# A change to a kernel

A Trainium2 kernel in raw Bass. Each change is traced through the code before it is run; then its result is given, and at the end why.

## The inputs

From the reference program:

~~~python
kernel_name = 'mk_recurrent_d1_jaxref_r8_5989d0'
_drawn_inputs = setup_inputs
def setup_inputs(seed: int=0):
    np.random.seed(seed)
    _w = jnp.asarray
    def _L0_attn_setup():
        import jax, jax.numpy as jnp
        import numpy as np
        import math
        B, S, DM = (1, 256, 512)
        H, HKV, HD = (32, 8, 128)
        EPS = 1e-06
        NEG_INF = -1e+30
        def _alibi_slopes(n_heads: int) -> np.ndarray:
            start = 2 ** (-2 ** (-(math.log2(n_heads) - 3)))
            return np.array([start * start ** i for i in range(n_heads)], dtype=np.float32)
        def _rmsnorm(t, w):
            tf = t.astype(jnp.float32)
            inv = jax.lax.rsqrt(jnp.mean(tf * tf, axis=-1, keepdims=True) + EPS)
            return (tf * inv * w).astype(t.dtype)
        key = jax.random.key(seed)
        ks = jax.random.split(key, 5)
        std = 0.02
        return {'x': jax.random.normal(ks[0], (B, S, DM), dtype=jnp.float32), 'Wq': jax.random.normal(ks[1], (H * HD, DM), dtype=jnp.float32) * std, 'Wk': jax.random.normal(ks[2], (HKV * HD, DM), dtype=jnp.float32) * std, 'Wv': jax.random.normal(ks[3], (HKV * HD, DM), dtype=jnp.float32) * std, 'Wo': jax.random.normal(ks[4], (H * HD, DM), dtype=jnp.float32).T * (std / math.sqrt(2 * 32)), 'q_norm_w': jnp.ones((HD,), dtype=jnp.float32), 'k_norm_w': jnp.ones((HD,), dtype=jnp.float32)}
    _L0_attn_in = _L0_attn_setup()
    def _L0_ffn_setup():
        import jax, jax.numpy as jnp
        import numpy as np
        ALPHA = 32
        R = 16
        SCALING = ALPHA / R
        key = jax.random.key(seed)
        k1, k2, k3, k4 = jax.random.split(key, 4)
        B_, S, D = (4, 256, 512)
        H, r, O = (8, R, 512)
        x = jax.random.normal(k1, (B_, S, D), dtype=jnp.float32)
        A = jax.random.normal(k2, (H, r, D), dtype=jnp.float32) * 0.02
        Bm = jax.random.normal(k3, (H, O, r), dtype=jnp.float32) * 0.02
        Wr = jax.random.normal(k4, (H, D), dtype=jnp.float32) * 0.02
        br = jnp.zeros((H,), dtype=jnp.float32)
        return {'x': x, 'A': A, 'B': Bm, 'Wr': Wr, 'br': br}
    _L0_ffn_in = _L0_ffn_setup()
    _d = {'L0_attn_x': _L0_attn_in['x'], 'L0_attn_Wq': _L0_attn_in['Wq'], 'L0_attn_Wk': _L0_attn_in['Wk'], 'L0_attn_Wv': _L0_attn_in['Wv'], 'L0_attn_Wo': _L0_attn_in['Wo'], 'L0_attn_q_norm_w': _L0_attn_in['q_norm_w'], 'L0_attn_k_norm_w': _L0_attn_in['k_norm_w'], 'L0_ffn_A': _L0_ffn_in['A'], 'L0_ffn_B': _L0_ffn_in['B'], 'L0_ffn_Wr': _L0_ffn_in['Wr'], 'L0_ffn_br': _L0_ffn_in['br']}
    _x0 = _d['L0_attn_x']
    _d['L0_attn_x'] = jax.random.normal(jax.random.fold_in(jax.random.key(seed), 1), (2, 512, 512), dtype=_x0.dtype)
    del _x0
    return _d
def setup_inputs(seed=0):
    import zlib
    import numpy as np
    out = dict(_drawn_inputs(seed))
    spreads = {'L0_attn_q_norm_w': (1.0, 0.6), 'L0_attn_k_norm_w': (1.0, 0.6), 'L0_ffn_br': (0.0, 0.8)}
    factors = {'L0_attn_Wq': 8.0,
     'L0_attn_Wk': 8.0,
     'L0_attn_Wv': 8.0,
     'L0_attn_Wo': 8.0,
     'L0_ffn_A': 8.0,
     'L0_ffn_B': 8.0,
     'L0_ffn_Wr': 8.0}
    for name, (base, spread) in spreads.items():
        noise = np.random.default_rng([zlib.crc32(name.encode()), seed]).standard_normal(out[name].shape)
        drawn = base * np.exp(spread * noise) if base else spread * noise
        out[name] = jnp.asarray(drawn.astype(out[name].dtype))
    for name, factor in factors.items():
        out[name] = (out[name] * factor).astype(out[name].dtype)
    return out
~~~

## The kernel

This version passes the check below. Parts that the changes do not touch are left out, as marked.

~~~python
from contextlib import ExitStack
import numpy as np
import concourse.bass as bass
from concourse import mybir
F32 = mybir.dt.float32
F32R = mybir.dt.float32r
ALU = mybir.AluOpType
ACT = mybir.ActivationFunctionType
AX = mybir.AxisListType
P = 128
BATCH, SEQ, DM = 2, 512, 512
HEADS, GROUPS, HD = 32, 8, 128
HPG = HEADS // GROUPS
QB = SEQ // P
BLOCKS = BATCH * QB
UNITS = GROUPS * BLOCKS
KC = DM // P
QW = HPG * HD
NORMED = HPG + 1
QK = NORMED * HD
QKV = QK + HD
# ... lines 22 to 29 left out
BY_PE = BLOCKS - 2
SILU_SLOT = 4
# ... lines 32 to 38 stand in the diff
C_FACTOR = C_SLOPE + HEADS
C_END = C_FACTOR + GROUPS * NORMED
def constants():
# ... lines 42 to 45 left out
    c[:, C_IDENT:C_DIST] = np.eye(P)
    d = np.arange(P)[:, None] + (SEQ - P) - np.arange(SEQ)[None, :]
    c[:, C_DIST:C_SLOPE] = np.where(d < 0, MASKED, d)
    c[:, C_SLOPE:C_FACTOR] = slopes
    f = np.full((GROUPS, NORMED), math.sqrt(HD))
    f[:, :HPG] = -1.0 / slopes.astype(np.float64).reshape(GROUPS, HPG)
    c[:, C_FACTOR:] = f.reshape(1, -1)
    return c
def counter(per_unit):
    n = len(per_unit)
    def value(g, t, e):
        return g * sum(per_unit) + (t // n) * sum(per_unit) + sum(per_unit[:t % n]) + e
    return value
ONE = counter([1] * BLOCKS)
TWO = counter([2] * BLOCKS)
# ... lines 61 to 68 stand in the diff
def keys_of(t):
    return t % QB + 1
def build(nc, x, wqkv, wo, aw, bt, br, qkw, consts, y):
    with ExitStack() as ctx:
        def sb(name, shape, dt=F32):
            return ctx.enter_context(nc.sbuf_tensor(name, [P, *shape], dt))
        def psum(name, shape):
            return ctx.enter_context(nc.psum_tensor(name, [P, *shape], F32))
        def sem(name):
            return ctx.enter_context(nc.semaphore(name))
        cst = sb("cst", [C_END])
        ident = cst[:, C_IDENT:C_DIST]
        qkw_sb = sb("qkw_sb", [2])
        br_sb = sb("br_sb", [EXPERTS])
        x_sb = sb("x_sb", [BLOCKS, DM])
        xt_hi, xt_lo = (sb(f"xt_{p}", [KC, BLOCKS * P], F32R) for p in ("hi", "lo"))
        w_raw = sb("w_raw", [KC, QKV])
        w_hi, w_lo = (sb(f"w_{p}", [KC, QKV], F32R) for p in ("hi", "lo"))
# ... lines 87 to 89 left out
        qk_norm = sb("qk_norm", [NORMED, HD])
# ... lines 91 to 93 left out
        k_hi, k_lo = (sb(f"k_{p}", [BATCH, SEQ], F32R) for p in ("hi", "lo"))
        v_hi, v_lo = (sb(f"v_{p}", [BATCH, QB, HD], F32R) for p in ("hi", "lo"))
        probs = sb("probs", [HPG, SEQ])
        squared = sb("squared", [QUADS, 2, QB * HPG // 2 * QUAD])
        turning = nc.dram_tensor("turning", (2, QUADS, P, SEQ), F32, kind="Internal").ap()
        moved = [x_sb[:, n * QB:(n + 1) * QB, :].rearrange("p q (s n) -> p q s n", s=2) for n in range(2)]
        pt_hi, pt_lo = (sb(f"pt_{p}", [QB, HPG * P], F32R) for p in ("hi", "lo"))
        bt_hi, bt_lo = pt_hi[:, QB - 1, :], pt_lo[:, QB - 1, :]
# ... lines 102 to 122 left out
        low = probs[:, 0:2, 2 * P:4 * P].rearrange("p a (s l) -> p a s l", s=2)
# ... lines 124 to 126 left out
        lt_hi = pt_hi[:, 2, :].rearrange("p (a s n) -> p a s n", a=2, s=2)
        lt_lo = pt_lo[:, 2, :].rearrange("p (a s n) -> p a s n", a=2, s=2)
        bt_raw = gate[:, BLOCKS - 1, :]
        late_probs = squared[:, :, :, :].rearrange("p k s n -> p k (s n)")
# ... lines 131 to 144 stand in the diff
        low_ps = [b[:, :].rearrange("p (s n) -> p s n", s=2) for b in ffn_ps]
        lt_ps = [score_ps[:, b, 0:2 * P].rearrange("p (s n) -> p s n", s=2) for b in (0, 0, 0, 1)]
# ... lines 147 to 151 left out
        w_first = [sem(f"w_first{c}") for c in range(KC)]
# ... lines 153 to 165 left out
        xt_lo_done = sem("xt_lo_done")
# ... lines 167 to 176 left out
        lt_lo_done = sem("lt_lo_done")
# ... lines 178 to 187 left out
        qkv_ready = sem("qkv_ready")
        squares_ready = sem("squares_ready")
# ... lines 190 to 194 left out
        v_lo_ready = sem("v_lo_ready")
        qk_turned = sem("qk_turned")
        qk_hi_ready = sem("qk_hi_ready")
        k_full_ready = sem("k_full_ready")
        qk_lo_ready = sem("qk_lo_ready")
        scores_ready = sem("scores_ready")
        scores_taken = sem("scores_taken")
        biased_ready = sem("biased_ready")
# ... lines 203 to 209 left out
        pt_hi_ready = sem("pt_hi_ready")
        pt_lo_by_pool = sem("pt_lo_by_pool")
        pt_lo_by_dve = sem("pt_lo_by_dve")
# ... lines 213 to 216 left out
        acc_ready = sem("acc_ready")
# ... lines 218 to 223 left out
        def pipeline(eng, slot):
            with eng.Fori(0, GROUPS - 1) as g:
                for t in range(3, BLOCKS + 3):
                    slot(g, t, GROUPS)
            for t in range(3, BY_PE):
                slot(GROUPS - 1, t, 1)
        def here(t, left):
            return 0 <= t < BLOCKS * left
# ... lines 232 to 238 stand in the diff
            return moved[t % 2][:, :, :, j * P // 2:(j + 1) * P // 2]
        def by_quad(part, j):
            return part[:, j, :].rearrange("p (a s n) -> p a s n", a=QUADS, s=2)
# ... lines 242 to 248 left out
        def _(sp):
            def load_x(t):
                sp.dma_start(x_sb[:, t, :], x[t * P:(t + 1) * P, :]).then_inc(x_loaded[t], 16)
            def load_w(c):
                sp.dma_start(w_raw[:, c, :], wqkv[0:1, :, c * QKV:(c + 1) * QKV].rearrange("a p n -> p (a n)")).then_inc(w_first[c], 16)
            load_x(0)
            load_w(0)
            sp.dma_start(ident, consts[:, C_IDENT:C_DIST]).then_inc(ident_loaded, 16)
            load_x(1)
            for c in range(1, KC):
                load_w(c)
            load_x(2)
            sp.dma_start(aw_raw, aw.rearrange("p (c n) -> p c n", c=KC)).then_inc(ffn_loaded, 16)
            sp.dma_start(cst[:, C_DIST:C_END], consts[:, C_DIST:C_END]).then_inc(small_loaded, 16)
# ... lines 263 to 270 left out
            def move_probs(g, t):
                i, to = t % QB, moved[t % 2]
# ... lines 273 to 282 left out
            def next_w(g, chunks):
                sp.wait_ge(w_lo_done, g * KC + KC)
                for c in chunks:
                    sp.dma_start(w_raw[:, c, :], wqkv[bass.ds(g + 1, 1), :, c * QKV:(c + 1) * QKV].rearrange("a p n -> p (a n)")).then_inc(w_loaded, 16)
# ... lines 287 to 290 left out
            def slot(g, t, left):
                if here(t, left):
# ... lines 293 to 297 left out
                if left == 1 and t == 3:
                    sp.wait_ge(w_lo_done, GROUPS * KC)
                    sp.dma_start(w_raw[:, :, :].rearrange("p c n -> p (c n)").rearrange("p (t n) -> p t n", n=DM),
                                 x[0:(BLOCKS - 2) * P, :].rearrange("(t p) n -> p t n", p=P)).then_inc(x_again, 16)
                    sp.wait_ge(wo_lo_done, GROUPS * HPG)
# ... lines 303 to 317 left out
        def _(pool):
            nc.gpsimd.memset(minus_half[:, :], -0.5).then_inc(half_set, 1)
            nc.gpsimd.memset(squares[:, :, HD:HD + 1], HD * RMS_EPS).then_inc(eps_set, 1)
            nc.gpsimd.memset(acc[:, :, :], 0.0).then_inc(acc_ready, 1)
# ... lines 322 to 325 left out
            def split_w(group, chunks=range(KC)):
                for c in chunks:
                    pool.wait_ge(w_hi_done, group * KC + (c + 1))
                    nc.gpsimd.tensor_tensor(w_lo[:, c, :], w_raw[:, c, :], w_hi[:, c, :].bitcast(F32),
                                            ALU.subtract).then_inc(w_lo_done, 1)
            def split_wo(group, heads):
                for h in heads:
                    pool.wait_ge(wo_hi_done, group * HPG + (h + 1))
                    nc.gpsimd.tensor_tensor(wo_lo[:, h, :], wo_raw[:, h, :], wo_hi[:, h, :].bitcast(F32),
                                            ALU.subtract).then_inc(wo_lo_done, 1)
            def inverse_rms(g, u):
                pool.wait_ge(sums_ready, ONE(g, u, 1))
                nc.gpsimd.tensor_tensor(inv_rms[:, :], sums[:, :], minus_half[:, 0:NORMED],
                                        ALU.pow).then_inc(inv_rms_ready, 1)
                pool.wait_ge(inv_rms_ready, ONE(g, u, 1))
                pool.wait_ge(factor_set, g + (u // BLOCKS + 1))
# ... lines 342 to 351 stand in the diff
                pool.wait_ge(gated_ready, m + 1)
                nc.gpsimd.tensor_tensor(acc[:, m, :], acc[:, m, :], x_late[m], ALU.add).then_inc(y_ready, 1)
# ... lines 354 to 358 left out
            def slot(g, t, left):
                w_due = t % BLOCKS in (5, 6) and here(t - t % BLOCKS + BLOCKS, left)
                if here(t + 1, left):
                    inverse_rms(g, t + 1)
                if w_due and t % BLOCKS == 6:
                    split_w(g + 1, range(EARLY_W, KC))
                if t % BLOCKS == 2 and here(t, left) and t > 2:
                    split_wo(g + t // BLOCKS, range(0, HPG))
                if here(t - 1, left):
# ... lines 368 to 370 left out
            def end(g):
                inverse_rms(g, BLOCKS - 1)
                turned_lo(g, BY_PE - 1)
# ... lines 374 to 394 left out
            slot(0, 2, GROUPS)
            pipeline(pool, slot)
            end(GROUPS - 1)
        @block.scalar
        def _(act):
            def split_w(group, chunks):
                if 0 in chunks:
                    act.wait_ge(w_loaded, group * 16 * KC)
# ... lines 403 to 412 left out
                for h in heads:
                    nc.scalar.activation(wo_hi[:, h, :], wo_raw[:, h, :], ACT.Copy).then_inc(wo_hi_done, 1)
# ... lines 415 to 421 stand in the diff
                for b in range(2):
                    nc.scalar.activation(route[:, b, :], logits[:, b, :], ACT.Exp, bias=logit_max[:, b:b + 1], scale=-1.0,
# ... lines 424 to 432 left out
            def exponentials(g, t, heads):
                n = keys_of(t) * P
                for h in heads:
                    act.wait_ge(biased_ready, PER_HEAD(g, t, h + 1))
                    nc.scalar.activation(probs[:, h, 0:n], probs[:, h, 0:n], ACT.Exp, bias=neg_max[:, h:h + 1],
                                         scale=-1.0, accum_out=total[:, h:h + 1]).then_inc(exp_ready, 1)
            def normalize_probs(g, t, heads, to=probs):
                n = keys_of(t) * P
                act.wait_ge(recip_ready, TWO(g, t, heads[0] // 2 + 1))
                for h in heads:
                    nc.scalar.activation(to[:, h, 0:n], probs[:, h, 0:n], ACT.Copy,
                                         scale=recip[:, h:h + 1]).then_inc(probs_ready, 1)
# ... lines 445 to 453 stand in the diff
                if ui == 0:
                    nc.scalar.activation(k_full[:, :], k_ps, ACT.Copy, scale=qkw_sb[:, 1:2]).then_inc(k_full_ready, 1)
                nc.scalar.activation(k_hi[:, b, ui * P:(ui + 1) * P], k_ps, ACT.Copy, scale=qkw_sb[:, 1:2]).then_inc(qk_hi_ready, 1)
            def square_qk(g, u):
                act.wait_ge(qkv_ready, ONE(g, u, 1))
                nc.scalar.activation(squares[:, :, 0:HD], qkv_flat[:, 0:QK].rearrange("p (h d) -> p h d", h=NORMED),
                                     ACT.Square).then_inc(squares_ready, 1)
            def value_hi(g, u):
                nc.scalar.activation(v_hi[:, u // QB % BATCH, u % QB, :], v_ps, ACT.Copy).then_inc(v_hi_ready, 1)
            def moved_hi(g, t):
                act.wait_ge(probs_moved, MOVED(g, t, 32))
                if t > 0:
                    act.wait_ge(mix_ready, ONE(g, t, 0))
                for j in range(t % QB + 1):
                    nc.scalar.activation(by_quad(pt_hi, j), moved_block(t, j), ACT.Copy).then_inc(pt_hi_ready, 1)
            def turned_hi(t, n):
                act.wait_ge(probs_turned, last_turns(t) + n + 1)
                if n == 0:
                    act.wait_ge(mix_ready, ONE(GROUPS - 1, t, 0))
                nc.scalar.activation(pt_hi[:, n, :], turn_bank(n), ACT.Copy).then_inc(pt_hi_ready, 1)
            def slot(g, t, left):
                w_due = t % BLOCKS in (5, 6) and here(t - t % BLOCKS + BLOCKS, left)
                wo_due = t % BLOCKS == 2 and here(t, left) and t > 2
                if here(t + 1, left):
                    square_qk(g, t + 1)
# ... lines 479 to 492 stand in the diff
                if here(t, left):
                    normalize_probs(g, t, range(2, HPG))
                if w_due and t % BLOCKS == 6:
# ... lines 496 to 505 stand in the diff
                    gates()
            def end(g):
# ... lines 508 to 510 left out
                exponentials(g, before, range(0, 2))
                moved_hi(g, before - 1)
                for pair in range(2):
                    act.wait_ge(probs_written[pair], WRITTEN(g, before, 0))
                normalize_probs(g, before, range(0, 2), late_probs)
# ... lines 516 to 522 stand in the diff
                normalize_probs(g, last, range(0, 2))
                for n in range(keys_of(before)):
                    turned_hi(before, n)
                exponentials(g, last, range(2, HPG))
                normalize_probs(g, last, range(2, HPG))
                mixed_hi(g, before, 1)
                for n in range(keys_of(last)):
# ... lines 530 to 533 left out
            split_first_w(range(1, KC))
# ... lines 535 to 549 left out
            turned_qk_hi(0, 0)
# ... lines 551 to 553 left out
            exponentials(0, 0, range(0, 2))
            keep_gate_in(0)
            exponentials(0, 0, range(2, HPG))
            normalize_probs(0, 0, range(0, 2))
            turned_qk_hi(0, 1)
# ... lines 559 to 569 left out
            exponentials(0, 1, range(0, 2))
            route_exp(3)
            exponentials(0, 1, range(2, HPG))
            normalize_probs(0, 1, range(0, 2))
            turned_qk_hi(0, 2)
# ... lines 575 to 582 left out
            moved_hi(0, 0)
            slot(0, 2, GROUPS)
            pipeline(act, slot)
            end(GROUPS - 1)
        @block.vector
        def _(dve):
            nc.vector.memset(aw_hi[:, 0, :].bitcast(F32), 0.0).then_inc(aw_zeroed, 1)
            nc.vector.memset(aw_hi[:, 1:KC, :].bitcast(F32), 0.0).then_inc(aw_zeroed, 1)
            nc.vector.memset(aw_lo.bitcast(F32), 0.0).then_inc(aw_zeroed, 1)
            def moments_of(t):
                dve.wait_ge(x_loaded[t], 16)
                nc.vector.bn_stats(bn[:, t, :], x_sb[:, t, :]).then_inc(bn_done, 1)
# ... lines 595 to 598 left out
            def normalize_x(t):
                dve.wait_ge(rstd_done, t + 1)
                nc.vector.tensor_scalar(x_sb[:, t, :], x_sb[:, t, :], moments[:, t, 0:1], rstd[:, t:t + 1],
                                        ALU.subtract, ALU.mult).then_inc(xn_done, 1)
            def split_first_w(c):
                dve.wait_ge(w_hi_done, c + 1)
                dve.wait_ge(w_lo_done, c)
                nc.vector.tensor_tensor(w_lo[:, c, :], w_raw[:, c, :], w_hi[:, c, :].bitcast(F32),
                                        ALU.subtract).then_inc(w_lo_done, 1)
# ... lines 608 to 614 stand in the diff
                for b in range(2):
                    nc.vector.tensor_tensor_reduce(logits[:, b, :], low_ps[p % 2][:, b, LOW:LOW + EXPERTS], br_sb[:, :],
# ... lines 617 to 627 left out
            def turned_low_lo(p):
                dve.wait_ge(lt_hi_done, p + 1)
                nc.vector.tensor_tensor(lt_lo[:, p % 2, :, :], lt_ps[p], lt_hi[:, p % 2, :, :].bitcast(F32),
                                        ALU.subtract).then_inc(lt_lo_done, 1)
            def set_slope(g, t):
                if t > 0:
                    dve.wait_ge(biased_ready, PER_HEAD(g, t, 0))
                col = (g + t // BLOCKS) * HPG
                nc.vector.tensor_copy(slope[:, :], cst[:, bass.ds(col + C_SLOPE, HPG)]).then_inc(slope_set, 1)
                dve.wait_ge(slope_set, g + (t // BLOCKS + 1))
            def set_factor(g, u):
                if u > 0:
                    dve.wait_ge(inv_ready, ONE(g, u, 0))
                col = (g + u // BLOCKS) * NORMED
                nc.vector.tensor_copy(factor[:, :], cst[:, bass.ds(col + C_FACTOR, NORMED)]).then_inc(factor_set, 1)
            def bias(g, t, h, at_end=False):
                n = keys_of(t) * P
                dve.wait_ge(scores_ready, PER_HEAD(g, t, h + 1))
                if t > 0 and h % 2 == 0 and not at_end:
# ... lines 647 to 653 stand in the diff
                nc.vector.reciprocal(recip[:, h:h + 2], total[:, h:h + 2]).then_inc(recip_ready, 1)
            def square_probs(g, t, h):
                n = keys_of(t) * P
                dve.wait_ge(probs_ready, PER_HEAD(g, t, h + 2))
# ... lines 658 to 671 stand in the diff
                                                   op0=ALU.mult, op1=ALU.subtract).then_inc(qk_lo_ready, 1)
                dve.wait_ge(qk_hi_ready, TWO(g, u, 2))
                nc.vector.scalar_tensor_tensor(out=k_lo[:, b, ks], in0=k_ps, scalar=qkw_sb[:, 1:2], in1=k_hi[:, b, ks].bitcast(F32),
                                               op0=ALU.mult, op1=ALU.subtract).then_inc(qk_lo_ready, 1)
            def mixed_lo(g, u, left):
                dve.wait_ge(o_hi_ready, ONE(g, u, 1))
                nc.vector.tensor_tensor(o_part(o_lo, u, left), mixed(u, left), o_part(o_hi, u, left).bitcast(F32),
                                        ALU.subtract).then_inc(o_lo_ready, 1)
            def square_sums(g, u):
                dve.wait_ge(squares_ready, ONE(g, u, 1))
                if u == 0:
                    dve.wait_ge(eps_set, 1)
                nc.vector.tensor_reduce(sums[:, :], squares[:, :, :], AX.X, ALU.add).then_inc(sums_ready, 1)
            def value_lo(g, u):
                b, ui = u // QB % BATCH, u % QB
                dve.wait_ge(v_hi_ready, ONE(g, u, 1))
                nc.vector.tensor_tensor(v_lo[:, b, ui, :], v_ps, v_hi[:, b, ui, :].bitcast(F32), ALU.subtract).then_inc(v_lo_ready, 1)
            def normalize_qk(g, u):
# ... lines 690 to 700 stand in the diff
                                        ALU.subtract).then_inc(pt_lo_by_dve, 1)
            def add_out(g, u):
                m = u % BLOCKS
                dve.wait_ge(out_ready, ONE(g, u, 1))
                nc.vector.tensor_tensor(acc[:, m, :], out_ps[:, :], acc[:, m, :], ALU.add).then_inc(acc_ready, 1)
            def last_y(m, k, share, cols):
                dve.wait_ge(rest_ready, m - (BLOCKS - 2) + 1)
                dve.wait_ge(out_ready, ONE(GROUPS - 1, BLOCKS - 2, k + 1))
                nc.vector.tensor_tensor(acc[:, m, cols], share, gate[:, m, cols], ALU.mult).then_inc(share_gated, 1)
# ... lines 710 to 743 stand in the diff
                bias(g, before, 1)
                square_sums(g, last)
                value_lo(g, last)
                reciprocals(g, before, 0)
                bias(g, before, 2)
                bias(g, before, 3)
                normalize_qk(g, last)
# ... lines 751 to 757 stand in the diff
                mixed_lo(g, before - 1, 1)
                reciprocals(g, last, 0)
                turned_lo(before, 0)
                bias(g, last, 2, at_end=True)
                bias(g, last, 3, at_end=True)
                for n in range(1, keys_of(before)):
# ... lines 764 to 767 left out
                for n in range(keys_of(last)):
                    turned_lo(last, n)
                last_y(before, 0, out_ps[:, :], slice(0, DM))
                mixed_lo(g, last, 1)
                for k, cols in enumerate(halves):
                    last_y(last, k + 1, score_ps[:, k, 0:DM // 2], cols)
# ... lines 774 to 783 left out
            nc.vector.tensor_tensor(aw_lo[:, :, 0:LOW + EXPERTS], aw_raw[:, :, :], aw_hi[:, :, 0:LOW + EXPERTS].bitcast(F32),
                                    ALU.subtract).then_inc(ffn_lo_done, 1)
            moments_of(2)
            square_sums(0, 0)
# ... lines 788 to 790 left out
            set_factor(0, 0)
            set_slope(0, 0)
            normalize_qk(0, 0)
# ... lines 794 to 796 left out
            nc.vector.tensor_tensor(bt_lo, bt_raw, bt_hi.bitcast(F32), ALU.subtract).then_inc(ffn_lo_done, 1)
# ... lines 798 to 803 left out
            square_sums(0, 1)
# ... lines 805 to 808 left out
            turned_qk_lo(0, 0)
            normalize_qk(0, 1)
            bias(0, 0, 0)
            bias(0, 0, 1)
# ... lines 813 to 815 left out
            bias(0, 0, 2)
            bias(0, 0, 3)
# ... lines 818 to 821 left out
            turned_qk_lo(0, 1)
# ... lines 823 to 826 left out
            square_probs(0, 0, 0)
            square_sums(0, 2)
            value_lo(0, 2)
            turned_x_lo(6)
            normalize_qk(0, 2)
            turned_x_lo(7)
            router_logits(2)
            square_probs(0, 0, 2)
            bias(0, 1, 0)
            bias(0, 1, 1)
            scale_low(2)
            router_logits(3)
            bias(0, 1, 2)
            bias(0, 1, 3)
            reciprocals(0, 1, 0)
            scale_low(3)
            turned_qk_lo(0, 2)
# ... lines 844 to 846 left out
            square_probs(0, 1, 0)
            square_probs(0, 1, 2)
            dve.wait_ge(acc_ready, 1)
            slot(0, 2, GROUPS)
            pipeline(dve, slot)
            end(GROUPS - 1)
        @block.tensor
        def _(pe):
# ... lines 855 to 858 left out
            def project(g, t, chunks=range(KC)):
                m = t % BLOCKS
                rows = slice(m * P, (m + 1) * P)
                if 0 in chunks:
                    if t > 0:
                        pe.wait_ge(qk_norm_ready, ONE(g, t - 1, 1))
                        pe.wait_ge(v_lo_ready, ONE(g, t - 1, 1))
                    if t < 2:
                        pe.wait_ge(xt_lo_done, t + 1)
                for c in chunks:
                    if m == 0:
                        pe.wait_ge(w_lo_done, (g + t // BLOCKS) * KC + (c + 1))
                    for bank, lo, hi in ((0, 0, QW), (1, QW, QKV)):
                        last = three(qkv_ps[:, bank, 0:hi - lo], xt_hi[:, c, rows], xt_lo[:, c, rows],
                                     w_hi[:, c, lo:hi], w_lo[:, c, lo:hi], c == 0, c == KC - 1)
                    if m == BLOCKS - 1 and c < EARLY_W:
                        last.then_inc(w_left, 1)
                if KC - 1 in chunks:
                    last.then_inc(qkv_ready, 1)
            def turn_x(t):
                pe.wait_ge(xn_done, t + 1)
                if t == 4:
                    pe.wait_ge(qk_hi_ready, 1)
                elif t == 5:
                    pe.wait_ge(qk_lo_ready, 1)
                elif t >= 6:
                    pe.wait_ge(qk_lo_ready, t - 4)
# ... lines 886 to 892 stand in the diff
                    pe.wait_ge(ffn_lo_done, 1)
                if p >= 2:
                    pe.wait_ge(gate_in_kept, p + 1)
                pe.wait_ge(xt_lo_done, 2 * p + 2)
                for b in range(2):
                    rows = slice((2 * p + b) * P, (2 * p + b + 1) * P)
                    for c in range(KC):
                        last = three(low_ps[p % 2][:, b, :], xt_hi[:, c, rows], xt_lo[:, c, rows],
                                     aw_hi[:, c, :], aw_lo[:, c, :], c == 0, c == KC - 1)
                last.then_inc(low_done, 1)
            def turn_low(p):
                pe.wait_ge(low_scaled, 2 * p + 2)
                if p == 1:
                    pe.wait_ge(biased_ready, PER_HEAD(0, 0, 3))
                elif p >= 2:
                    pe.wait_ge(biased_ready, PER_HEAD(0, 1, p + 1))
                for b in range(2):
                    tr = pe.transpose(lt_ps[p][:, b, :], low[:, p % 2, b, :], ident)
                tr.then_inc(low_turned, 1)
            def gate_in(t):
                if t == 0:
                    pe.wait_ge(ffn_lo_done, 2)
                pe.wait_ge(lt_lo_done, t // 2 + 1)
                if t in (2, 3):
                    pe.wait_ge(gate_in_kept, t - 1)
                elif t == 6:
                    pe.wait_ge(gate_in_kept, 6)
                elif t == 7:
# ... lines 921 to 924 left out
            def scores(g, t, h):
                n, hs, b = keys_of(t) * P, slice(h * HD, (h + 1) * HD), t // QB % BATCH
                if h == 0:
# ... lines 928 to 938 stand in the diff
                    last = three(out, q_hi[:, hs], q_lo[:, hs], k_hi[:, b, 0:n], k_lo[:, b, 0:n], True, True)
                last.then_inc(scores_ready, 1)
            def turn_q(g, u):
                pe.wait_ge(qk_norm_ready, ONE(g, u, 1))
                if u < 3:
                    pe.wait_ge(xt_lo_done, (4, 6, BLOCKS)[u])
# ... lines 945 to 954 stand in the diff
                    pe.wait_ge(probs_ready, PER_HEAD(GROUPS - 1, t, HPG))
                if t == BY_PE and n == 1:
                    pe.wait_ge(v_lo_ready, ONE(GROUPS - 1, BLOCKS - 1, 1))
                if t == BY_PE and n == 2:
                    pe.wait_ge(qk_lo_ready, K_AND_Q_LO(GROUPS - 1, BLOCKS, 0))
                for h in range(HPG):
                    tr = pe.transpose(turn_bank(n)[:, h * P:(h + 1) * P], source[:, h, n * P:(n + 1) * P], ident)
                tr.then_inc(probs_turned, 1)
            def mix(g, u, left):
                i, b = u % QB, u // QB % BATCH
                pe.wait_ge(v_lo_ready, ONE(g, u, 1))
                if u > 0:
# ... lines 967 to 977 stand in the diff
                pe.wait_ge(o_lo_ready, ONE(g, u, 1))
                pe.wait_ge(acc_ready, 1 + ONE(g, u - 1, 1))
                for h in range(HPG):
                    if u % BLOCKS == 0:
                        pe.wait_ge(wo_lo_done, (g + u // BLOCKS) * HPG + (h + 1))
                    last = three(out_ps[:, :], o_hi[:, h, :], o_lo[:, h, :], wo_hi[:, h, :], wo_lo[:, h, :], h == 0, h == HPG - 1)
                last.then_inc(out_ready, 1)
            def last_out(g, u):
                pe.wait_ge(o_lo_ready, ONE(g, u, 1))
                pe.wait_ge(biased_ready, PER_HEAD(g, u, HPG))
                for k, cols in enumerate(halves):
                    for h in range(HPG):
                        last = three(score_ps[:, k, 0:DM // 2], o_hi[:, h, :], o_lo[:, h, :],
                                     wo_hi[:, h, cols], wo_lo[:, h, cols], h == 0, h == HPG - 1)
# ... lines 992 to 1009 stand in the diff
                before, last = BLOCKS - 2, BLOCKS - 1
                scores(g, before, 0)
                scores(g, before, 1)
                mix(g, before - 2, 1)
                scores(g, before, 2)
# ... lines 1015 to 1021 stand in the diff
                mix(g, before - 1, 1)
                for n in range(keys_of(before)):
                    turn_probs(before, n)
                scores(g, last, 2)
                scores(g, last, 3)
# ... lines 1027 to 1031 left out
                for n in range(2, keys_of(last)):
# ... lines 1033 to 1037 left out
            for _ in range(WARMING):
                pe.matmul(score_ps[:, 0, 0:AW], zeros[:, 0:P], zeros, start=True, stop=True)
# ... lines 1040 to 1043 left out
            project(0, 0, range(2, KC))
# ... lines 1045 to 1048 left out
            project(0, 1, range(2, KC))
            turn_low(0)
            turn_q(0, 0)
            turn_k(0, 0)
# ... lines 1053 to 1055 left out
            scores(0, 0, 0)
            scores(0, 0, 1)
            gate_in(0)
            scores(0, 0, 2)
            scores(0, 0, 3)
            turn_q(0, 1)
            turn_k(0, 1)
            project(0, 2, range(0, 2))
            turn_low(1)
            project(0, 2, range(2, KC))
# ... lines 1066 to 1071 left out
            scores(0, 1, 0)
            scores(0, 1, 1)
            low_ranks(3)
            turn_q(0, 2)
            turn_k(0, 2)
            scores(0, 1, 2)
            scores(0, 1, 3)
            project(0, 3, range(0, 2))
            turn_low(2)
            project(0, 3, range(2, KC))
# ... lines 1082 to 1087 left out
            slot(0, 2, GROUPS)
            pipeline(pe, slot)
            end(GROUPS - 1)
def kernel(L0_attn_x, L0_attn_Wq, L0_attn_Wk, L0_attn_Wv, L0_attn_Wo, L0_attn_q_norm_w, L0_attn_k_norm_w,
# ... lines 1092 to 1094 left out
    def by_group(w, heads):
        return np.asarray(w).reshape(GROUPS, heads * HD, KC, P).transpose(0, 3, 2, 1)
    wqkv = np.concatenate([by_group(L0_attn_Wq, HPG), by_group(L0_attn_Wk, 1), by_group(L0_attn_Wv, 1)], axis=3)
    wo = np.asarray(L0_attn_Wo).reshape(DM, GROUPS, HPG, HD).transpose(1, 3, 2, 0)
    aw = np.concatenate([np.asarray(L0_ffn_A).reshape(LOW, DM), np.asarray(L0_ffn_Wr)], axis=0)
    aw = aw.reshape(LOW + EXPERTS, KC, P).transpose(2, 1, 0)
# ... lines 1101 to 1117 left out
~~~

## The check

Each version is built for the chip and then run in the instruction-level simulator with its race detector on. The run must end, and the outputs must be finite and agree with the reference within bounds. A version can fail by a data race, a semaphore race, a deadlock, NaN or inf, wrong values, a read of memory that it has not written, or a refusal by the build. The simulator fills memory that was never written with NaN and refuses most reads of bytes that still belong to an earlier tile.

## Change 1, to the kernel above

~~~diff
--- before.py
+++ after.py
@@ -32,7 +32,6 @@
 EARLY_W = 2
 QUAD = 32
 QUADS = P // QUAD
-LO_BY_DVE = (2, 3)
 C_IDENT = 0
 C_DIST = C_IDENT + P
 C_SLOPE = C_DIST + SEQ
@@ -61,8 +60,6 @@
 PER_HEAD = counter([HPG] * BLOCKS)
 PER_KEY_BLOCK = counter([i + 1 for i in range(QB)] * BATCH)
 PER_BATCH = counter(([1] + [0] * (QB - 1)) * BATCH)
-LO_POOL = counter([1, 2, 3, QB - len(LO_BY_DVE)] * BATCH)
-LO_DVE = counter([0, 0, 0, len(LO_BY_DVE)] * BATCH)
 WRITTEN = counter([16 * QUADS] * BLOCKS)
 MOVED = counter([32] * BLOCKS)
 K_AND_Q_LO = counter(([1] + [2] * (QB - 1)) * BATCH)
@@ -131,14 +128,15 @@
         x_late = [w_raw[:, :, :].rearrange("p c n -> p (c n)")[:, m * DM:(m + 1) * DM] for m in range(BLOCKS - 2)]
         x_late += [wo_raw[:, m, :] for m in range(2)]
         qkv_ps = psum("qkv_ps", [2, 512])
-        score_ps = psum("score_ps", [2, 512])
-        turn_ps = psum("turn_ps", [2, 512])
+        score_ps = psum("score_ps", [3, 512])
+        turn_ps = psum("turn_ps", [512])
         mix_ps = psum("mix_ps", [512])
         mixed_by_head = mix_ps[:, :].rearrange("p (h n) -> p h n", h=HPG)
         mixed_by_quad = mix_ps[:, :].rearrange("p (a h n) -> p h a n", a=QUADS, h=HPG)
         out_ps = psum("out_ps", [512])
         qkv_flat = qkv_ps[:, :, :].rearrange("p a n -> p (a n)")
         v_ps = qkv_flat[:, QK:QKV]
+        x_turn_ps = [turn_ps[:, :], score_ps[:, 2, :]]
         halves = [slice(0, DM // 2), slice(DM // 2, DM)]
         ffn_ps = [mix_ps, out_ps]
         gate_ps = [ffn_ps[b] for b in (0, 1, 0, 1, 0, 1, 1, 0)]
@@ -232,7 +230,13 @@
         def by_pe(t, left):
             return left == 1 and t >= BY_PE
         def turn_bank(n):
-            return (qkv_ps[:, 0, :], qkv_ps[:, 1, :], turn_ps[:, 1, :], turn_ps[:, 0, :])[n]
+            return (qkv_ps[:, 0, :], qkv_ps[:, 1, :], turn_ps[:, :], score_ps[:, 2, :])[n]
+        def k_turn_ps(u, left):
+            if u < 3:
+                return score_ps[:, 2, 0:P]
+            return qkv_ps[:, 1, 0:P] if left == 1 and u == BLOCKS - 1 else out_ps[:, 0:P]
+        def score_bank(t, h):
+            return score_ps[:, h % (3 if t >= 2 else 2), 0:keys_of(t) * P]
         def last_turns(t):
             return sum(keys_of(u) for u in range(BY_PE, t))
         def moved_block(t, j):
@@ -342,10 +346,9 @@
                 nc.gpsimd.tensor_tensor(inv[:, :], inv_rms[:, :], factor[:, :], ALU.mult).then_inc(inv_ready, 1)
             def turned_lo(g, t):
                 for j in range(t % QB + 1):
-                    if t % QB < QB - 1 or j not in LO_BY_DVE:
-                        pool.wait_ge(pt_hi_ready, PER_KEY_BLOCK(g, t, j + 1))
-                        nc.gpsimd.tensor_tensor(by_quad(pt_lo, j), moved_block(t, j), by_quad(pt_hi, j).bitcast(F32),
-                                                ALU.subtract).then_inc(pt_lo_by_pool, 1)
+                    pool.wait_ge(pt_hi_ready, PER_KEY_BLOCK(g, t, j + 1))
+                    nc.gpsimd.tensor_tensor(by_quad(pt_lo, j), moved_block(t, j), by_quad(pt_hi, j).bitcast(F32),
+                                            ALU.subtract).then_inc(pt_lo_by_pool, 1)
             def finish_y(m):
                 pool.wait_ge(acc_ready, 1 + ONE(GROUPS - 1, m, 1))
                 nc.gpsimd.tensor_tensor(acc[:, m, :], acc[:, m, :], gate[:, m, :], ALU.mult).then_inc(gated_ready, 1)
@@ -415,7 +418,7 @@
             def turned_x_hi(t):
                 act.wait_ge(xt_turned, t + 1)
                 nc.scalar.activation(xt_hi[:, :, t * P:(t + 1) * P],
-                                     turn_ps[:, t % 2, :].rearrange("p (c n) -> p c n", c=KC),
+                                     x_turn_ps[t % 2].rearrange("p (c n) -> p c n", c=KC),
                                      ACT.Copy).then_inc(xt_hi_done, 1)
             def route_exp(p):
                 act.wait_ge(logits_done, 2 * p + 2)
@@ -445,9 +448,9 @@
             def mixed_hi(g, u, left):
                 act.wait_ge(mix_ready, ONE(g, u, 1))
                 nc.scalar.activation(o_part(o_hi, u, left), mixed(u, left), ACT.Copy).then_inc(o_hi_ready, 1)
-            def turned_qk_hi(g, u):
+            def turned_qk_hi(g, u, left=GROUPS):
                 b, ui = u // QB % BATCH, u % QB
-                q_ps, k_ps = turn_ps[:, 0, :], turn_ps[:, 1, 0:P]
+                q_ps, k_ps = turn_ps[:, :], k_turn_ps(u, left)
                 act.wait_ge(qk_turned, TWO(g, u, 1))
                 nc.scalar.activation(q_hi[:, :] if ui > 0 else q_full[:, :], q_ps, ACT.Copy, scale=qkw_sb[:, 0:1]).then_inc(qk_hi_ready, 1)
                 act.wait_ge(qk_turned, TWO(g, u, 2))
@@ -479,14 +482,12 @@
                     value_hi(g, t + 1)
                 if here(t, left):
                     exponentials(g, t, range(0, 2))
+                if here(t, left):
+                    exponentials(g, t, range(2, HPG))
                 if w_due and t % BLOCKS == 6:
                     split_w(g + 1, range(2, 3))
                 if here(t, left):
                     normalize_probs(g, t, range(0, 2))
-                if here(t - 1, left):
-                    moved_hi(g, t - 1)
-                if here(t, left):
-                    exponentials(g, t, range(2, HPG))
                 if wo_due:
                     act.wait_ge(out_ready, ONE(g, t - 2, 0))
                     split_wo(g + t // BLOCKS, range(0, 2))
@@ -496,10 +497,12 @@
                     split_w(g + 1, range(3, KC))
                 if wo_due:
                     split_wo(g + t // BLOCKS, range(2, HPG))
+                if here(t + 1, left):
+                    turned_qk_hi(g, t + 1, left)
                 if here(t - 2, left):
                     mixed_hi(g, t - 2, left)
-                if here(t + 1, left):
-                    turned_qk_hi(g, t + 1)
+                if here(t - 1, left):
+                    moved_hi(g, t - 1)
                 if w_due and t % BLOCKS == 5:
                     split_w(g + 1, range(0, EARLY_W))
                 if left == 1 and t == SILU_SLOT:
@@ -516,7 +519,7 @@
                 exponentials(g, before, range(2, HPG))
                 act.wait_ge(out_ready, ONE(g, before - 3, 1))
                 mixed_hi(g, before - 2, 1)
-                turned_qk_hi(g, last)
+                turned_qk_hi(g, last, 1)
                 normalize_probs(g, before, range(2, HPG), late_probs)
                 exponentials(g, last, range(0, 2))
                 mixed_hi(g, before - 1, 1)
@@ -608,7 +611,7 @@
             def turned_x_lo(t):
                 dve.wait_ge(xt_hi_done, t + 1)
                 nc.vector.tensor_tensor(xt_lo[:, :, t * P:(t + 1) * P],
-                                        turn_ps[:, t % 2, :].rearrange("p (c n) -> p c n", c=KC),
+                                        x_turn_ps[t % 2].rearrange("p (c n) -> p c n", c=KC),
                                         xt_hi[:, :, t * P:(t + 1) * P].bitcast(F32), ALU.subtract).then_inc(xt_lo_done, 1)
             def router_logits(p):
                 dve.wait_ge(low_done, p + 1)
@@ -647,7 +650,7 @@
                     dve.wait_ge(probs_squared, TWO(g, t - 1, h // 2 + 1))
                 dve.sem_inc(scores_taken, 1)
                 nc.vector.tensor_tensor_reduce(
-                    probs[:, h, 0:n], score_ps[:, h % 2, 0:n], cst[:, C_DIST + SEQ - n:C_DIST + SEQ],
+                    probs[:, h, 0:n], score_bank(t, h), cst[:, C_DIST + SEQ - n:C_DIST + SEQ],
                     slope[:, h:h + 1], HUGE, ALU.add, ALU.min, neg_max[:, h:h + 1]).then_inc(biased_ready, 1)
             def reciprocals(g, t, h):
                 dve.wait_ge(exp_ready, PER_HEAD(g, t, h + 2))
@@ -658,14 +661,14 @@
                 if t > 0:
                     dve.wait_ge(probs_written[h // 2], WRITTEN(g, t, 0))
                 if t >= 2 and h == 2:
-                    dve.wait_ge(pt_lo_by_pool, LO_POOL(g, t - 1, 0))
+                    dve.wait_ge(pt_lo_by_pool, PER_KEY_BLOCK(g, t - 1, 0))
                 blocks = squared[:, :, h // 2, :].rearrange("p k (j h n) -> p h j k n", j=QB, h=HPG // 2)
                 nc.vector.transpose(blocks[:, :, 0:keys_of(t), :, :],
                                     probs[:, h:h + 2, 0:n].rearrange("p h (j k n) -> p h j k n", k=QUADS, n=QUAD)).then_inc(probs_squared, 1)
-            def turned_qk_lo(g, u):
+            def turned_qk_lo(g, u, left=GROUPS):
                 b, ui = u // QB % BATCH, u % QB
                 ks = slice(ui * P, (ui + 1) * P)
-                q_ps, k_ps = turn_ps[:, 0, :], turn_ps[:, 1, 0:P]
+                q_ps, k_ps = turn_ps[:, :], k_turn_ps(u, left)
                 if ui > 0:
                     dve.wait_ge(qk_hi_ready, TWO(g, u, 1))
                     nc.vector.scalar_tensor_tensor(out=q_lo[:, :], in0=q_ps, scalar=qkw_sb[:, 0:1], in1=q_hi[:, :].bitcast(F32),
@@ -690,11 +693,6 @@
                 dve.wait_ge(inv_ready, ONE(g, u, 1))
                 nc.vector.tensor_tensor(qk_norm[:, :, :], qkv_flat[:, 0:QK].rearrange("p (h d) -> p h d", h=NORMED),
                                         inv[:, :].unsqueeze(2).broadcast_to([P, NORMED, HD]), ALU.mult).then_inc(qk_norm_ready, 1)
-            def moved_lo(g, t):
-                for j in LO_BY_DVE:
-                    dve.wait_ge(pt_hi_ready, PER_KEY_BLOCK(g, t, j + 1))
-                    nc.vector.tensor_tensor(by_quad(pt_lo, j), moved_block(t, j), by_quad(pt_hi, j).bitcast(F32),
-                                            ALU.subtract).then_inc(pt_lo_by_dve, 1)
             def turned_lo(t, n):
                 dve.wait_ge(pt_hi_ready, PER_KEY_BLOCK(GROUPS - 1, t, n + 1))
                 nc.vector.tensor_tensor(pt_lo[:, n, :], turn_bank(n), pt_hi[:, n, :].bitcast(F32),
@@ -710,34 +708,35 @@
                 dve.wait_ge(share_gated, k + 1)
                 nc.vector.tensor_tensor(acc[:, m, cols], acc[:, m, cols], x_late[m][:, cols], ALU.add).then_inc(last_y_ready, 1)
             def slot(g, t, left):
-                if t % BLOCKS == 0 and here(t, left):
-                    set_slope(g, t)
-                if here(t + 1, left):
-                    if (t + 1) % BLOCKS == 0:
-                        set_factor(g, t + 1)
-                    square_sums(g, t + 1)
                 if here(t, left):
                     bias(g, t, 0)
                     bias(g, t, 1)
                 if here(t + 1, left):
+                    square_sums(g, t + 1)
+                if here(t, left):
+                    bias(g, t, 2)
+                    bias(g, t, 3)
+                if (t + 1) % BLOCKS == 0 and here(t + 1, left):
+                    set_slope(g, t + 1)
+                if here(t + 1, left):
                     value_lo(g, t + 1)
-                    normalize_qk(g, t + 1)
                 if here(t, left):
                     reciprocals(g, t, 0)
-                    bias(g, t, 2)
-                    bias(g, t, 3)
+                if here(t + 1, left):
+                    normalize_qk(g, t + 1)
+                if (t + 2) % BLOCKS == 0 and here(t + 2, left):
+                    set_factor(g, t + 2)
+                if here(t, left):
                     reciprocals(g, t, 2)
-                    square_probs(g, t, 0)
                 if here(t - 3, left):
                     add_out(g, t - 3)
                 if here(t, left):
+                    square_probs(g, t, 0)
                     square_probs(g, t, 2)
+                if here(t + 1, left):
+                    turned_qk_lo(g, t + 1, left)
                 if here(t - 2, left):
                     mixed_lo(g, t - 2, left)
-                if here(t + 1, left):
-                    turned_qk_lo(g, t + 1)
-                if here(t - 1, left) and (t - 1) % QB == QB - 1:
-                    moved_lo(g, t - 1)
             def end(g):
                 before, last = BLOCKS - 2, BLOCKS - 1
                 bias(g, before, 0)
@@ -751,7 +750,7 @@
                 reciprocals(g, before, 2)
                 add_out(g, before - 3)
                 mixed_lo(g, before - 2, 1)
-                turned_qk_lo(g, last)
+                turned_qk_lo(g, last, 1)
                 add_out(g, before - 2)
                 bias(g, last, 0, at_end=True)
                 bias(g, last, 1, at_end=True)
@@ -886,7 +885,7 @@
                 elif t >= 2:
                     pe.wait_ge(xt_lo_done, t - 1)
                 for c in range(KC):
-                    tr = pe.transpose(turn_ps[:, t % 2, c * P:(c + 1) * P], x_sb[:, t, c * P:(c + 1) * P], ident)
+                    tr = pe.transpose(x_turn_ps[t % 2][:, c * P:(c + 1) * P], x_sb[:, t, c * P:(c + 1) * P], ident)
                 tr.then_inc(xt_turned, 1)
             def low_ranks(p):
                 if p == 0:
@@ -928,11 +927,16 @@
                     pe.wait_ge(qk_lo_ready, K_AND_Q_LO(g, t + 1, 0))
                     if t % QB == 0:
                         pe.wait_ge(k_full_ready, PER_BATCH(g, t, 1))
-                if t > 0 or h >= 2:
-                    pe.wait_ge(biased_ready, PER_HEAD(g, t, h - 1))
-                if t < 2 and h == 0:
-                    pe.wait_ge(lt_lo_done, t + 1)
-                out = score_ps[:, h % 2, 0:n]
+                if t < 2:
+                    if t > 0 or h >= 2:
+                        pe.wait_ge(biased_ready, PER_HEAD(g, t, h - 1))
+                    if h == 0:
+                        pe.wait_ge(lt_lo_done, t + 1)
+                elif h == 0:
+                    pe.wait_ge(biased_ready, PER_HEAD(g, t, 0))
+                elif h == 3:
+                    pe.wait_ge(biased_ready, PER_HEAD(g, t, 1))
+                out = score_bank(t, h)
                 if t % QB == 0:
                     last = pe.matmul(out, q_full[:, hs], k_full[:, :], start=True, stop=True)
                 else:
@@ -945,10 +949,14 @@
                 else:
                     pe.wait_ge(qk_lo_ready, K_AND_Q_LO(g, u, 0))
                 for h in range(HPG):
-                    tr = pe.transpose(turn_ps[:, 0, h * P:(h + 1) * P], qk_norm[:, h, :], ident)
+                    tr = pe.transpose(turn_ps[:, h * P:(h + 1) * P], qk_norm[:, h, :], ident)
                 tr.then_inc(qk_turned, 1)
-            def turn_k(g, u):
-                pe.transpose(turn_ps[:, 1, 0:P], qk_norm[:, HPG, :], ident).then_inc(qk_turned, 1)
+            def turn_k(g, u, left=GROUPS):
+                if left == 1 and u == BLOCKS - 1:
+                    pe.wait_ge(v_lo_ready, ONE(g, u, 1))
+                elif u > 3:
+                    pe.wait_ge(acc_ready, 1 + ONE(g, u - 4, 1))
+                pe.transpose(k_turn_ps(u, left), qk_norm[:, HPG, :], ident).then_inc(qk_turned, 1)
             def turn_probs(t, n):
                 source = probs if t == BLOCKS - 1 else late_probs
                 if n == 0:
@@ -967,11 +975,9 @@
                     pe.wait_ge(o_lo_ready, ONE(g, u - 1, 1))
                 for j in range(i + 1):
                     if by_pe(u, left):
-                        pe.wait_ge(pt_lo_by_dve, LO_DVE(g, BY_PE, 0) + last_turns(u) + j + 1)
-                    elif i == QB - 1 and j in LO_BY_DVE:
-                        pe.wait_ge(pt_lo_by_dve, LO_DVE(g, u, j - LO_BY_DVE[0] + 1))
+                        pe.wait_ge(pt_lo_by_dve, last_turns(u) + j + 1)
                     else:
-                        pe.wait_ge(pt_lo_by_pool, LO_POOL(g, u, j + 1))
+                        pe.wait_ge(pt_lo_by_pool, PER_KEY_BLOCK(g, u, j + 1))
                     last = three(mix_ps[:, :], v_hi[:, b, j, :], v_lo[:, b, j, :], pt_hi[:, j, :], pt_lo[:, j, :], j == 0, j == i)
                 last.then_inc(mix_ready, 1)
             def out(g, u):
@@ -992,18 +998,15 @@
                     last.then_inc(out_ready, 1)
             def slot(g, t, left):
                 if here(t, left):
-                    scores(g, t, 0)
-                    scores(g, t, 1)
+                    for h in range(HPG):
+                        scores(g, t, h)
                 if here(t - 3, left):
                     out(g, t - 3)
-                if here(t, left):
-                    scores(g, t, 2)
-                    scores(g, t, 3)
                 if here(t - 2, left):
                     mix(g, t - 2, left)
                 if here(t + 1, left):
                     turn_q(g, t + 1)
-                    turn_k(g, t + 1)
+                    turn_k(g, t + 1, left)
                 if here(t + 2, left):
                     project(g, t + 2)
             def end(g):
@@ -1015,7 +1018,7 @@
                 scores(g, before, 3)
                 out(g, before - 3)
                 turn_q(g, last)
-                turn_k(g, last)
+                turn_k(g, last, 1)
                 out(g, before - 2)
                 scores(g, last, 0)
                 scores(g, last, 1)
~~~

### Trace

1. The diff, in order.
 - `LO_BY_DVE`, `LO_POOL` and `LO_DVE` go.
 - PSUM: `score_ps` grows to 3 banks, `turn_ps` shrinks to 1, and `x_turn_ps` covers `turn_ps` and score bank 2.
 - `turn_bank(2)` becomes `turn_ps` and `turn_bank(3)` score bank 2. `k_turn_ps` and `score_bank` are new.
 - Pool's `turned_lo` takes every block.
 - ACT: x and q/k reads are re-pointed. In the slot, all `exponentials` run before `normalize_probs`, and `moved_hi` goes after `turned_qk_hi` and `mixed_hi`.
 - DVE: sources are re-pointed, the `square_probs` wait uses `PER_KEY_BLOCK`, `moved_lo` goes, and the slot is reordered, with `set_slope` and `set_factor` one slot earlier.
 - PE: `scores` waits are rewritten, `turn_k` gains waits, `mix` counts change, and four scores run before `out`.
 - `end`: three calls pass `left=1`.

2. PSUM space: 2+3+1+1+1 = 8 banks of 2 KiB, the whole memory as the Trainium skill gives it. Each score and each q transpose is at most 512 fp32, so one bank. No new operand puts PSUM on Pool: `turned_lo` reads `moved_block`, which is SBUF.

3. Counts of the low parts. Pool now increments 1, 2, 3, 4 times per block of a batch, which is `PER_KEY_BLOCK`, and `mix` waits on `PER_KEY_BLOCK(g, u, j + 1)`. `pt_lo_by_dve` is now incremented only in `turned_lo`, at the end, so `last_turns(u) + j + 1` starts at 1. For u=6, `last_turns` is 0; for u=7 it is 3. Both match.
 Is `pt_lo` block 2 overwritten under a running mix? Pool waits `pt_hi_ready`, and ACT's `moved_hi` waits `mix_ready, ONE(g, t, 0)`, so the earlier mix has completed.

4. The `moved` buffers have period 2. Can unit t's move land while Pool reads unit t-2? `square_probs(t, 2)` waits `PER_KEY_BLOCK(g, t-1, 0)`, all blocks through t-2, and each Pool block follows ACT's read. The lines of `move_probs` are left out but unchanged; the increments they rest on now cover all four blocks.

5. Scores in three banks. For t=3: heads 0,1,2 use banks 0,1,2 and head 3 bank 0. Head 0 waits `PER_HEAD(g, t, 0)`, every bias of t-1; head 3 waits `PER_HEAD(g, t, 1)`, the bias that read bank 0. `bias` reads through the same `score_bank`.
 At t=2, bank 2 last held k of unit 2 and an odd x transpose. `scores(0,2,0)` waits `K_AND_Q_LO(0,3,0)`, and `turn_q(0,2)` earlier waited `xt_lo_done` 8. Bank 1 also held `lt_ps[3]`; `gate_in(6)` on PE waits `lt_lo_done` 4 beforehand. In later groups blocks 0 and 1 are t=8, 9, so the three-bank form holds on both sides.

6. Prologue transposes. Even x shares `turn_ps` with q; odd x shares score bank 2 with k. This is the old pairing renamed. `turn_x(5)` waits `qk_lo_ready` 1 (k of unit 0), `turn_x(6)` 2 (q of unit 1), `turn_x(7)` 3 (k of unit 1). Scores for t=0, 1 stay in banks 0 and 1.

7. k in `out_ps`. In slot t, PE issues `out(t-3)`, then `turn_k(t+1)` waits `acc_ready` at `1 + ONE(g, t-3, 1)`, so DVE has taken that sum. Does the next `out(t-2)` overwrite k before it is split? `scores(t+1, 0)` comes first and waits `K_AND_Q_LO(g, t+2, 0)`, through unit t+1. DVE's `k_lo` itself waits ACT's second `qk_hi_ready`, so both readers are done, including when ui=0 and `k_full` precedes `k_hi` in ACT's strict FIFO.

8. Unit 3 gets no `acc_ready` wait. `out_ps` then last held `gate_in(6)`, whose `keep_gate_in` lines are left out. They run before slot(0,2), because the slot bodies hold none. `turn_q(0,3)` waits `qk_norm_ready` 4, from DVE's `normalize_qk(0,3)`, which follows `square_sums`, which waits ACT's `square_qk(0,3)` at the start of slot 2. That chain is behind a keep on ACT or on DVE alike. The low-rank readers precede it too.

9. The last unit. `turn_k(7, 1)` writes `qkv_ps` bank 1, columns 0:128. Raw k there was consumed before `qk_norm_ready`, which `turn_q` waited for; v in the same bank is released by `v_lo_ready, ONE(g, u, 1)`. ACT and DVE calls in `end` both pass 1, so all three name the same bank. Slots with left=1 reach u=6 only, and use `out_ps` consistently.
 Does `turn_probs(6, 1)`, into the same bank, overwrite k? `scores(last, 0)` precedes it on PE and waits all of unit 7's splits.

10. `turn_bank(3)` on score bank 2: used only for unit 7. `turn_probs(7, 0)` waits all four `probs_ready`, which follow all four biases, so head 2's read is over. `last_out` writes banks 0 and 1 only. `turn_bank(2)` is `turn_ps`, guarded by the printed `qk_lo_ready` wait at n=2.

11. Slope and factor. `set_slope(g, 8)` runs in slot 7 after `bias(7, 3)`; its wait `PER_HEAD(g, 8, 0)` is then the previous instruction's count, and `slope_set` reaches g+2. `set_factor(g, 8)` runs in slot 6 after `normalize_qk(7)`, whose inv wait is `ONE(g, 8, 0)`; Pool cannot be reading factor. Pool's `inverse_rms(8)` waits g+2 as before. The final left=1 slots stop at t=5 and reach neither.

12. Cycles, slot t. PE's `turn_k` needs DVE `add_out(t-3)`, which follows `reciprocals(t, 2)`, needing ACT's exponentials, now ahead of every ACT wait on turns. `normalize_qk(t+1)` needs Pool's inverse, which follows Pool's slot t-1 `turned_lo(t-2)`, fed by the end of ACT's slot t-1. ACT's `turned_qk_hi` follows both normalizations, whose reciprocals precede DVE's `square_probs`. `mix(t-2)` needs slot t-1 work only. At t=6 Pool holds for weight chunk 3 after `inverse_rms(7)`; at t=10 ACT needs `out(7)`, issued after score 3 once `biased` head 0 is in. No edge returns.

13. Reordered SBUF reuse. `mixed_hi(t-2)` writes `o_hi` after `mix_ready`, and PE issues `mix` after `out(t-3)`; the Trainium skill states MATMULs complete in program order. In the slot, `q_hi` is rewritten after `qk_turned`, behind all four scores. In the slot, `bias` rewrites `probs` only after `probs_squared`, and `total` is rewritten only after `reciprocals` on DVE.

14. Weighing. No printed access is left unordered, no count is short and no cycle appears. The riskiest new access is the k transpose into `out_ps`, closed by `pe.wait_ge(acc_ready, 1 + ONE(g, u - 4, 1))` ahead of it and by the `qk_lo_ready` wait in `scores` behind it; unit 3 rests on `qk_norm_ready`. The forecast is that the version passes.

Verdict before the run: it passes the check (chance of passing: 86 in 100).

### Result

The version passed the check. It also gave the right result on a Trainium2 chip.

## Why change 1 passed

A near version failed with a data race:

~~~text
PsumBankConflict: PSUM bank conflict (core 0): Activation READ(qkv_ps) and the earlier PE WRITE(qkv_ps) both use PSUM bank 1, partitions 0-31, and nothing orders them: the earlier instruction is PE instruction #116 and engine Activation is only synchronized with PE instructions through #109.
Prior Instruction I-2509 :  PE Matmult out=[dt.float32@qkv_ps_set+768:[[1024, 128], [1, 128]]] in=[dt.float32@cst_set:[[712, 128], [1, 128]], dt.float32@qk_norm_set+512:[[640, 128], [1, 128]]] start_tensor_calc=True stop_tensor_calc=True is_transpose=True tile_size=(128, 128) tile_position=(0, 0)  update:S[qk_turned]++1
[cut]
~~~

From that version to this one (the hunks that bear on the fault; 12 others are left out):

~~~diff
--- before.py
+++ after.py
@@ -137,5 +137,4 @@
         qkv_flat = qkv_ps[:, :, :].rearrange("p a n -> p (a n)")
         v_ps = qkv_flat[:, QK:QKV]
-        k_turn_ps = qkv_flat[:, QKV:QKV + P]
         x_turn_ps = [turn_ps[:, :], score_ps[:, 2, :]]
         halves = [slice(0, DM // 2), slice(DM // 2, DM)]
@@ -233,4 +232,10 @@
         def turn_bank(n):
             return (qkv_ps[:, 0, :], qkv_ps[:, 1, :], turn_ps[:, :], score_ps[:, 2, :])[n]
+        def k_turn_ps(u, left):
+            if u < 3:
+                return score_ps[:, 2, 0:P]
+            return qkv_ps[:, 1, 0:P] if left == 1 and u == BLOCKS - 1 else out_ps[:, 0:P]
+        def score_bank(t, h):
+            return score_ps[:, h % (3 if t >= 2 else 2), 0:keys_of(t) * P]
         def last_turns(t):
             return sum(keys_of(u) for u in range(BY_PE, t))
@@ -946,6 +952,10 @@
                     tr = pe.transpose(turn_ps[:, h * P:(h + 1) * P], qk_norm[:, h, :], ident)
                 tr.then_inc(qk_turned, 1)
-            def turn_k(g, u):
-                pe.transpose(k_turn_ps, qk_norm[:, HPG, :], ident).then_inc(qk_turned, 1)
+            def turn_k(g, u, left=GROUPS):
+                if left == 1 and u == BLOCKS - 1:
+                    pe.wait_ge(v_lo_ready, ONE(g, u, 1))
+                elif u > 3:
+                    pe.wait_ge(acc_ready, 1 + ONE(g, u - 4, 1))
+                pe.transpose(k_turn_ps(u, left), qk_norm[:, HPG, :], ident).then_inc(qk_turned, 1)
             def turn_probs(t, n):
                 source = probs if t == BLOCKS - 1 else late_probs
@@ -1009,5 +1019,5 @@
                 out(g, before - 3)
                 turn_q(g, last)
-                turn_k(g, last)
+                turn_k(g, last, 1)
                 out(g, before - 2)
                 scores(g, last, 0)
~~~

The place most likely to break was the bank that takes the transposed k. In the near version it was `k_turn_ps = qkv_flat[:, QKV:QKV + P]`. With QK = 640 and QKV = 768 that is columns 256 to 383 of `qkv_ps` bank 1, the bank that also holds raw v, `qkv_flat[:, QK:QKV]`.

The message fits `turn_k`: output at `qkv_ps_set+768`, input at `qk_norm_set+512`, update `qk_turned`. The Activation instruction is not named. Two functions on that engine read the bank without waiting for the transpose: `square_qk`, whose columns 512 to 639 fall in it, and `value_hi`. The two PE numbers differ by 7, which is what `turn_low(0)`, `turn_q(0, 0)` and `turn_k(0, 0)` issue after `project(0, 1)`, so the transpose is probably unit 0's and the read one of unit 1's. Disjoint columns do not help, since the Trainium skill's PSUM page has two engines collide per bank and quadrant.

This version keeps the transposed k out of that bank for almost every unit. `k_turn_ps` gives score bank 2 for `u < 3` and `out_ps` afterwards, for `u > 3` behind `pe.wait_ge(acc_ready, 1 + ONE(g, u - 4, 1))`. Only the last unit's k goes to `qkv_ps` bank 1, behind `pe.wait_ge(v_lo_ready, ONE(g, u, 1))`. `value_lo` raises that semaphore after waiting on `v_hi_ready`, so both v reads are over.

The trace in hindsight. Step 9 met the near version's bank, which only the last unit's k still uses, and closed it with the `v_lo_ready` wait. Steps 5 and 6 closed score bank 2, the home for `u < 3`, and step 7 closed `out_ps`. Recounted: 2+3+1+1+1 = 8 banks; `last_turns` 0 and 3; `qk_norm_ready` 4 for unit 3.

Step 8 rested on the left-out body of `keep_gate_in`. Steps 4, 5 and 12 leaned partly on left-out lines: `move_probs`, the place of `gate_in(6)` in the PE prologue, and Pool's slot. The check and the chip run found no fault in these. Step 14 ranked `out_ps` as riskiest, while the near version failed in the `qkv_ps` bank.

To carry over. When a change moves a PSUM output into a bank that holds other live data, list every other engine's reader of that bank, at any column, and find the wait that orders each one against the new write.
